# A change to a kernel

A Trainium2 kernel in raw Bass. Each change is traced through the code before it is run; then its result is given, and at the end why.

## The inputs

From the reference program:

~~~python
kernel_name = 'mk_macaron_d4_jaxref_r8_82cc13'
~~~

The reference program's inputs, by name, type and shape:

~~~text
L0_attn_x: float32 [2, 512, 256]
L0_attn_q_w: float32 [256, 256]
L0_attn_k_w: float32 [256, 256]
L0_attn_v_w: float32 [256, 256]
L0_attn_g_w: float32 [256, 256]
L0_attn_out_w: float32 [256, 256]
L0_attn_fc1_w: float32 [256, 1024]
L0_attn_fc1_b: float32 [1024]
L0_attn_fc2_w: float32 [1024, 256]
L0_attn_fc2_b: float32 [256]
L0_attn_retn_norm_w: float32 [256]
L0_attn_final_norm_w: float32 [256]
L0_ffn_wg_router: float32 [32, 256]
L0_ffn_w_gate: float32 [32, 256, 176]
L0_ffn_w_up: float32 [32, 256, 176]
L0_ffn_w_down: float32 [32, 176, 256]
L0_ffn_ws_gate: float32 [256, 352]
L0_ffn_ws_up: float32 [256, 352]
L0_ffn_ws_down: float32 [352, 256]
L1_attn_Wq: float32 [256, 256]
L1_attn_bq: float32 [256]
L1_attn_Wk: float32 [256, 256]
L1_attn_bk: float32 [256]
L1_attn_Wv: float32 [256, 256]
L1_attn_bv: float32 [256]
L1_attn_Wo: float32 [256, 256]
L1_attn_bo: float32 [256]
L1_attn_Wi: float32 [256, 1]
L1_attn_bi: float32 [1]
L1_ffn_weight: float32 [256, 256]
L1_ffn_bias: float32 [256]
L2_attn_W_in: float32 [256, 1288]
L2_attn_conv_w: float32 [768, 4]
L2_attn_conv_b: float32 [768]
L2_attn_dt_bias: float32 [8]
L2_attn_A_log: float32 [8]
L2_attn_D_param: float32 [8]
L2_attn_norm_w: float32 [512]
L2_attn_W_out: float32 [512, 256]
L2_ffn_wg: float32 [256, 8]
L2_ffn_W: float32 [8, 256, 256]
L2_ffn_b: float32 [8, 256]
L3_attn_in_proj_w: float32 [256, 8512]
L3_attn_conv_w: float32 [4352, 4]
L3_attn_conv_b: float32 [4352]
L3_attn_dt_bias: float32 [64]
L3_attn_A_log: float32 [64]
L3_attn_D_param: float32 [64]
L3_attn_norm_w: float32 [4096]
L3_attn_out_proj_w: float32 [4096, 256]
L3_ffn_gate_w: float32 [8, 256]
L3_ffn_w1: float32 [8, 256, 176]
L3_ffn_w2: float32 [8, 176, 256]
L3_ffn_w3: float32 [8, 256, 176]
L3_ffn_sw1: float32 [256, 176]
L3_ffn_sw2: float32 [176, 256]
L3_ffn_sw3: float32 [256, 176]
~~~

## The kernel

This version passes the check below. Parts that the changes do not touch are left out, as marked.

~~~python
from contextlib import ExitStack
from itertools import chain
import concourse.bass as bass
from concourse import mybir
ALU = mybir.AluOpType
ACT = mybir.ActivationFunctionType
F32 = mybir.dt.float32
F32R = mybir.dt.float32r
BF16 = mybir.dt.bfloat16
U32 = mybir.dt.uint32
AX = mybir.AxisListType.X
ALL_STAGES = ["moe0", "ret", "moe0", "bin", "attn", "bin", "moe2", "ssd2", "moe2", "moe3", "ssd3", "moe3"]
STAGES = ALL_STAGES
EPS = 1e-5
NT = 8
WP, GU = 1248, 736
CAP = 384
MAIN = 256
SLOTS = 32 * CAP
ROWS = SLOTS + 32 * 1024
class Lane:
    def __init__(self, sem):
        self.sem, self.n, self.items, self.seen = sem, 0, [], {}
    def wait(self, *toks):
        for t in toks:
            if t is None:
                continue
            if isinstance(t, list):
                self.wait(*t)
                continue
            sem, val = t
            if val > self.seen.get(sem.name, 0):
                self.seen[sem.name] = val
                self.items.append((None, sem, val))
    def __call__(self, fn, *toks, inc=True):
        self.wait(*toks)
        if inc:
            self.n += 1
        self.items.append((fn, self.sem if inc else None, 1))
        return (self.sem, self.n)
    def dma(self, out, in_, sem, *toks):
        self.wait(*toks)
        sem.count += 16
        self.items.append((lambda e: e.dma_start(out, in_), sem.sem, 16))
        return (sem.sem, sem.count)
    def tok(self):
        return (self.sem, self.n)
    def unless_zero(self, flag, part):
        self.items.append((part, flag, None))
    def emit(self, eng):
        for fn, sem, val in self.items:
# ... lines 52 to 62 left out
class DmaSem:
    def __init__(self, sem):
        self.sem, self.count = sem, 0
class Slot:
    def __init__(self, ap):
        self.ap, self.free, self.toks = ap, [], []
class Ring:
    def __init__(self, aps):
        self.slots, self.i = [Slot(a) for a in aps], 0
    def take(self):
        for _ in self.slots:
            s = self.slots[self.i % len(self.slots)]
            self.i += 1
            if s.free is not None:
                s.toks, s.free = s.free, None
                return s
        raise ValueError("every buffer is in use")
def pipeline(gens, width, every=1, newest=False):
    gens, live, n = list(gens), [], 0
    while gens or live:
        if gens and len(live) < width and n % every == 0:
            live.append(gens.pop(0))
        n += 1
        done = [g for g in (live[::-1] if newest else live) if next(g, "end") == "end"]
        live = [g for g in live if g not in done]
def build(nc, D, out):
    ctx = ExitStack()
    with ctx:
        def sb(name, shape, dt=F32):
            return ctx.enter_context(nc.sbuf_tensor(name, shape, dt))
        def newsem(name):
            return ctx.enter_context(nc.semaphore(name))
        def dsem(name):
            return DmaSem(newsem(name))
        PE, V, A, G, SP = (Lane(newsem(n)) for n in ("s_pe", "s_v", "s_a", "s_g", "s_sp"))
        banks = [ctx.enter_context(nc.psum_tensor(f"ps{i}", [128, 512], F32)) for i in range(8)]
        PS = Ring([b[:, :] for b in banks])
        X = sb("X", [128, NT, 256])
# ... lines 101 to 104 left out
        striB, onesB = triB[:, 0, :], triB[:, 1, :]
# ... lines 106 to 111 left out
        NWORK, NWT = 13768, 25328
        views = {}
        def region(name, n, cut=None):
            with ExitStack() as over:
                views[name] = [(lo, hi, over.enter_context(nc.sbuf_tensor(f"{name}_r{lo}", [128, hi - lo], F32R)))
                               for lo, hi in ([(0, cut), (cut, n)] if cut else [(0, n)])]
            return sb(name, [128, n])[:, :]
        ering = region("ering", 5 * WP).rearrange("p (a b) -> p a b", a=5)
        work = region("work", NWORK)
        CUT = 17296
        wt = region("wt", NWT, CUT)
        H = region("H", NT * 256).rearrange("p (t d) -> p t d", t=NT)
        hT = region("hT", 2048).rearrange("p (c n) -> p c n", c=2)
        ERING = Ring([ering[:, i, :] for i in range(5)])
        top = {"work": 0, "wt": 0}
        def carve(region, shape):
            n = 1
            for s in shape:
# ... lines 130 to 139 left out
            return a
        def W(*shape):
            return carve("work", shape)
        def tt(L, o, a, b, op, *toks):
            return L(lambda e: e.tensor_tensor(o, a, b, op), *toks)
        def ts(L, o, a, s1, s2, op0, op1, *toks):
            if op1 is None:
                return L(lambda e: e.tensor_scalar(o, a, s1, None, op0), *toks)
            return L(lambda e: e.tensor_scalar(o, a, s1, s2, op0, op1), *toks)
        def stt(o, a, s, b, op0, op1, *toks):
            return V(lambda e: e.scalar_tensor_tensor(out=o, in0=a, scalar=s, in1=b, op0=op0, op1=op1), *toks)
        def red(o, a, op, *toks):
            return V(lambda e: e.tensor_reduce(o, a, AX, op), *toks)
        def rcp(o, a, *toks):
            return V(lambda e: e.reciprocal(o, a), *toks)
        def act(o, a, f, *toks, bias=None, scale=None, accum=None):
            kw = {}
            if bias is not None:
                kw["bias"] = bias
            if scale is not None:
                kw["scale"] = scale
            if accum is not None:
                kw["accum_out"] = accum
            return A(lambda e: e.activation(o, a, f, **kw), *toks)
        def mm(o, l, r, start, stop, *toks, inc=False):
            return PE(lambda e: e.matmul(o, l, r, start=start, stop=stop, skip_group_check=True), *toks, inc=inc)
        def tr(o, a, *toks, inc=False):
            return PE(lambda e: e.transpose(o, a, ident), *toks, inc=inc)
        def rnd(a):
            for lo, hi, t in views[a.tensor.name]:
                if lo <= a.offset < hi:
                    ap = [list(x) for x in a.ap]
                    assert a.offset + sum((n - 1) * abs(st) for st, n in ap[1:]) < hi
                    ap[0][0] = hi - lo
                    return bass.AP(tensor=t, offset=a.offset - lo, ap=ap)
        def f32(a):
            return rnd(a).bitcast(F32)
        def mm3(o, l, r, start, stop, *toks, inc=False):
            l, r = [rnd(x) for x in l], [rnd(x) for x in r]
            mm(o, l[0], r[0], start, False, list(toks))
            mm(o, l[0], r[1], False, False)
            return mm(o, l[1], r[0], False, stop, inc=inc)
        def mmx(o, l, r, *args, **kw):
            return (mm3 if isinstance(l, tuple) else mm)(o, l, r, *args, **kw)
        def each(f, x):
            return tuple(f(a) for a in x) if isinstance(x, tuple) else f(x)
        flip = [0]
        def evac(o, ps, *toks):
            flip[0] ^= 1
            if flip[0]:
                return act(o, ps, ACT.Copy, *toks)
            return V(lambda e: e.tensor_copy(o, ps), *toks)
        def bc(ap, shape):
            return ap.to_broadcast(shape)
        s_c = dsem("s_c")
# ... lines 195 to 202 left out
        for L in (PE, A, G, V):
            L.wait(V.tok(), t_cst)
        used = set(STAGES)
        wts, wtok = {}, {}
        pending = []
        def load(key, names):
            sem = dsem("s_w_" + key)
            todo = []
            for n, shape, bcast in names:
                a = carve("wt", shape)
                src = D[n]
                if bcast:
                    src = src.partition_broadcast(128)
                wts[n] = a
                todo.append((a, src))
            wtok[key] = (sem.sem, 16 * len(todo))
            pending.append((sem, todo))
        def issue():
            sem, todo = pending.pop(0)
            for a, src in todo:
                SP.dma(a, src, sem)
        def issue_all():
            while pending:
                issue()
        xready = [[t_x]] * NT
        def norm_a(t):
            k = V(lambda e: e.bn_stats(lst[:, t, :], X[:, t, :]), xready[t])
            k = V(lambda e: e.bn_aggr(lmv[:, t, :], lst[:, t, :]), k)
            return act(lrs[:, 0, t:t + 1], lmv[:, t, 1:2], ACT.Sqrt, k, bias=epsc[:, 0:1])
        def norm_b(t, dst, k):
            k = rcp(lrs[:, 1, t:t + 1], lrs[:, 0, t:t + 1], k)
            return ts(V, dst[:, t, :], X[:, t, :], lmv[:, t, 0:1], lrs[:, 1, t:t + 1], ALU.subtract, ALU.mult, k)
        def turn(dst, t, src, tok, scale=None):
            b = PS.take()
            for c in range(2):
                last = tr(b.ap[:, c * 128:(c + 1) * 128], src[:, c * 128:(c + 1) * 128], b.toks, tok, inc=(c == 1))
            if scale is None:
                k = evac(dst[:, :, tile_cols(t)], b.ap[:, 0:256].rearrange("p (c n) -> p c n", c=2), last)
            else:
                for c in range(2):
                    k = act(dst[:, c, tile_cols(t)], b.ap[:, c * 128:(c + 1) * 128], ACT.Identity, last,
                            scale=scale[:, c:c + 1])
            b.free = [k]
            return k
        def tail(t, hk, tk):
            k = norm_a(t)
            yield
            hk[t] = norm_b(t, H, k)
            yield
            tk[t] = turn(hT, t, H[:, t, :], hk[t])
        def finish(t):
            if eager:
                yield from tail(t, n_hk, n_tk)
        class Steps:
            def __init__(self):
                self.live = []
            def step(self):
                self.live = [g for g in self.live if next(g, "end") != "end"]
            def drain(self):
                while self.live:
                    self.step()
        def tile_cols(t):
            return slice(t * 128, (t + 1) * 128)
        def halve(t, tok):
            hi, lo = H[:, t, :].rearrange("p (c n) -> p c n", c=2), hT[:, :, tile_cols(t)]
            k = act(rnd(hi), lo, ACT.Copy, t_hT[t])
            return tt(V, rnd(lo), lo, f32(hi), ALU.subtract, k, tok)
        def route(key, E, K, softmax, gain):
            wr = wts[key + "_wr"]
            b = PS.take()
            for t in range(NT):
                for c in range(2):
                    last = mm(b.ap[:, t * E:(t + 1) * E], hT[:, c, tile_cols(t)], wr[:, c, :], c == 0, c == 1,
                              b.toks, t_hT[t], wtok[key], inc=(c == 1))
            lg = b.ap[:, 0:NT * E].rearrange("p (t e) -> p t e", e=E)
            s, s2, sel, cw = W(NT, E), W(NT, E), W(NT, E), W(NT, E)
            sm = W(4, NT)
            top8 = W(NT, 8)
            if softmax:
                k = red(sm[:, 0, :], lg, ALU.max, last)
                k = tt(V, s, lg, bc(sm[:, 0, :].unsqueeze(2), [128, NT, E]), ALU.subtract, k)
                b.free = [k]
                k = act(s2, s, ACT.Exp, k)
                k = red(sm[:, 1, :], s2, ALU.add, k)
                k = rcp(sm[:, 2, :], sm[:, 1, :], k)
                k = tt(V, s, s2, bc(sm[:, 2, :].unsqueeze(2), [128, NT, E]), ALU.mult, k)
            else:
                k = act(s, lg, ACT.Sigmoid, last)
                b.free = [k]
            for t in range(NT):
                V(lambda e, t=t: e.max(top8[:, t, :], s[:, t, :]), k)
            k = V.tok()
            if K > 1:
                k = red(sm[:, 1, :], top8[:, :, 0:K], ALU.add, k)
                k = ts(V, sm[:, 1, :], sm[:, 1, :], 1e-20, None, ALU.add, None, k)
                k = rcp(sm[:, 2, :], sm[:, 1, :], k)
            k = V(lambda e: e.memset(top8[:, :, K:8], -1.0), k)
            for t in range(NT):
                V(lambda e, t=t: e.match_replace(s2[:, t, :], top8[:, t, :], s[:, t, :], -1.0), k)
            k = ts(V, sel, s2, 0.0, None, ALU.is_lt, None, V.tok())
            k = tt(V, cw, s, sel, ALU.mult, k)
            if K > 1:
                k = tt(V, cw, cw, bc(sm[:, 2, :].unsqueeze(2), [128, NT, E]), ALU.mult, k)
            if gain != 1.0:
                k = ts(V, cw, cw, gain, None, ALU.mult, None, k)
            return cw, sel, k
        def load_expert(src, e):
            s = ERING.take()
            i = ERING.slots.index(s)
            return s, SP.dma(s.ap, src[e], esem[i], s.toks)
        def parts(w):
            return gate_up(each(lambda a: a[:, 0:GU], w)), down_rows(each(lambda a: a[:, GU:WP], w))
        def gate_up(w):
            return each(lambda a: a.rearrange("p (c f) -> p c f", c=2), w)
        def down_rows(w):
            return each(lambda a: a.rearrange("p (c d) -> p c d", c=2), w)
        def halve_expert(s, tk, whr, cut=slice(0, WP), by=G):
            h, w = whr.take(), s.ap[:, cut]
            k = act(rnd(h.ap), w, ACT.Copy, tk, h.toks)
            return h, (h.ap, w), tt(by, rnd(w), w, f32(h.ap), ALU.subtract, k)
        def swiglu(wgu, tk, a, a_toks, src, cols, sg, *toks):
            n = cols.stop - cols.start
            bg, bx, bu = PS.take(), PS.take(), PS.take()
# ... lines 326 to 347 left out
            return [k1, k2]
        def down(o, wd, a, cols, *toks, inc=True):
            mmx(o, each(lambda x: x[:, 0, cols], a), each(lambda x: x[:, 0, :], wd), True, False, list(toks))
            return mmx(o, each(lambda x: x[0:48, 1, cols], a), each(lambda x: x[0:48, 1, :], wd), False, True, inc=inc)
        def dense_up(w, tk, aT, sg, src=None, *toks):
            a = aT.take()
            if src is None:
                src = lambda c, cols: hT[:, c, cols]
            done = [swiglu(parts(w)[0], tk, a.ap, a.toks, src, slice(h * 512, h * 512 + 512), sg, t_hT, *toks) for h in range(2)]
            return a, done
# ... lines 358 to 375 left out
        def stage_moe3():
# ... lines 377 to 388 left out
            halves.append(halve_expert(*slots[1], whr))
            def rows(c, cols):
                t = cols.start // 128
                return H[:, t:t + 4, c * 128:(c + 1) * 128], hT[:, c, cols]
            def up(e):
                h, w, k = halves[e]
                return dense_up(w, k, aT, sg, rows, klo)
# ... lines 396 to 402 left out
                halves[e][0].free = [PE.tok()]
                if e + 4 < 9:
                    slots.append(load_expert(src, e + 4))
                prev = nxt
            end.drain()
            more.free = [PE.tok()]
        def indirect(out, out_off, in_, in_off, sem, *toks):
            def at(ap):
                return None if ap is None else bass.IndirectOffsetOnAxis(ap=ap, axis=0)
            G.wait(*toks)
            sem.count += 16
            G.items.append((lambda e: e.indirect_dma_start(out=out, out_offset=at(out_off), in_=in_,
                                                           in_offset=at(in_off)), sem.sem, 16))
            return (sem.sem, sem.count)
        def stage_moe0():
            nonlocal t_fill, t_yfill
            zeros = bc(zero[:, :].unsqueeze(1), [128, 32, 256])
            def slot_rows(a, i):
                return a[0:SLOTS, :].rearrange("(e s) d -> s e d", s=CAP)[i * 128:i * 128 + 128, :, :]
            src = D["moe0_w"]
            order = [32, 33] + list(range(32))
            slots = {}
            for e in order[0:4]:
                slots[e] = load_expert(src, e)
            if t_fill is None:
                kz = V(lambda e: e.memset(zero[:, :], 0.0))
                for i in range(MAIN // 128):
                    t_fill = SP.dma(slot_rows(xe, i), zeros, s_fill, kz)
                t_yfill = SP.dma(slot_rows(ye, MAIN // 128), zeros, s_yfill, kz)
                issue_all()
            cw, sel, k = route("moe0", 32, 6, True, 1.0)
            kcw = k
            selB, preB = W(NT, 16).bitcast(BF16), W(NT, 16).bitcast(BF16)
            k = V(lambda e: e.tensor_copy(selB, sel), k)
            k0 = V(lambda e: e.memset(preB[:, 0, :], 0.0))
            k = [k, k0]
            for t in range(1, NT):
                k = tt(V, preB[:, t, :], preB[:, t - 1, :], selB[:, t - 1, :], ALU.add, k)
            b = PS.take()
            mm(b.ap[:, 0:256], striB, selB.rearrange("p t e -> p (t e)"), True, False, b.toks, k)
            last = mm(b.ap[:, 0:256], onesB, preB.rearrange("p t e -> p (t e)"), False, True, inc=True)
            for t in range(NT):
                lcnt = mm(b.ap[:, 256:288], onesB, selB[:, t, :], False, t == NT - 1, inc=True)
            pos = b.ap[:, 0:256].rearrange("p (t e) -> p t e", e=32)
            keep, code = W(NT, 32), W(NT, 32)
            k1 = ts(V, keep, pos, float(CAP), None, ALU.is_lt, None, lcnt)
            k = tt(V, code, pos, bc(ecap[:, 0:32].unsqueeze(1), [128, NT, 32]), ALU.add, lcnt)
            most, over = W(1), W(1).bitcast(U32)
            km = red(most, b.ap[:, 256:288], ALU.max, lcnt)
            b.free = [k, km]
            km = ts(V, most, most, float(MAIN), None, ALU.is_gt, None, km)
            kover = V(lambda e: e.tensor_copy(over, most), km)
            drop = ecap[:, 32:288].rearrange("p (t e) -> p t e", e=32)
            k = tt(V, code, code, drop, ALU.subtract, k)
            k = tt(V, code, code, keep, ALU.mult, k, k1)
            k = tt(V, code, code, drop, ALU.add, k)
            kcode = tt(V, code, code, sel, ALU.mult, k)
            top = W(NT, 8)
            for t in range(NT):
                V(lambda e, t=t: e.max(top[:, t, :], code[:, t, :]), kcode)
            put, pf = W(NT, 6).bitcast(U32), W(NT, 6)
            k = ts(V, pf, top[:, :, 0:6], -1.0, None, ALU.add, None, V.tok())
            kput = V(lambda e: e.tensor_copy(put, pf), k)
            oG, s_of = Lane(newsem(f"s_og{si}")), dsem(f"s_of{si}")
            kf = oG.dma(slot_rows(xe, MAIN // 128), zeros, s_of, t_xe)
            oG.wait(kf)
            G.wait(kover)
            G.unless_zero(over[0:1, 0:1], oG)
            for t in range(NT):
                for i in range(6):
                    t_put = indirect(xe, put[:, t, i:i + 1], H[:, t, :], None, s_put, kput, hk, t_fill, t_xe)
            k = ts(V, pf, pf, float(SLOTS - 1), None, ALU.min, None, kput)
            kget = V(lambda e: e.tensor_copy(get[:, :, :], pf), k)
            eq = W(NT, 32)
            k = tt(V, cw, cw, keep, ALU.mult, kcw, k1)
            for i in range(6):
                k = tt(V, eq, code, bc(top[:, :, i:i + 1], [128, NT, 32]), ALU.is_equal, k, kcode)
                k = tt(V, eq, eq, cw, ALU.mult, k)
                k = red(wk[:, :, i], eq, ALU.add, k)
            kwk = ts(V, wk[:, :, :], wk[:, :, :], 0.5, None, ALU.mult, None, k)
            nj = MAIN // 128
            aD = Ring([W(2, 1024)])
            aT = Ring([(aD.slots[0].ap[:, :, i * 256:i * 256 + MAIN], aD.slots[0].ap[:, :, 512 + i * 256:512 + i * 256 + MAIN])
                       for i in range(2)])
            sgs = W(4, 512)
            sg = Ring([sgs[:, i, :] for i in range(4)])
# ... lines 489 to 493 left out
            def load_x(e):
                s = xs.take()
                j = xs.slots.index(s)
                xq.append((s, SP.dma(s.ap, xe[e * CAP:e * CAP + MAIN, :].rearrange("(j p) d -> p j d", p=128),
                                     s_xs[j], s.toks, t_put)))
            def expert(e):
                s, tk = slots[e]
                h, w, kw = gu[e] if e in gu else halve_expert(s, tk, wgr, slice(0, GU))
                x_, tx = xq[e]
                xt = xT.take()
                hi, lo = xt.ap
                b = PS.take()
                p = b.ap[:, 0:2 * MAIN].rearrange("p (c n) -> p c n", c=2)
                for c in range(2):
                    for j in range(nj):
                        last = tr(p[:, c, j * 128:(j + 1) * 128], x_.ap[:, j, c * 128:(c + 1) * 128], b.toks, tx,
                                  inc=(c == 1 and j == nj - 1))
                k = act(rnd(hi), p, ACT.Copy, last, xt.toks)
                kx = tt(V, rnd(lo), p, f32(hi), ALU.subtract, k, t_first)
                b.free = [kx]
                x_.free = [last]
                if e + 4 < 32:
                    load_x(e + 4)
                yield
                a = aT.take()
                done = swiglu(gate_up(w), kw, a.ap, [a.toks, t_first], lambda c, cols: (hi[:, c, :], lo[:, c, :]),
                              slice(0, MAIN), sg, kx)
                xt.free, h.free = [PE.tok()], [PE.tok()]
                h, w, kw = dn[e] if e in dn else halve_expert(s, tk, wdr, slice(GU, WP))
                yield
                o = yo.take()
                ko = []
                for js in (range(nj),):
                    b = PS.take()
                    for j in js:
                        last = down(b.ap[:, (j % 2) * 256:(j % 2) * 256 + 256], down_rows(w), a.ap, slice(j * 128, j * 128 + 128),
                                    b.toks, done, kw)
                    k = evac(o.ap[:, js[0]:js[-1] + 1, :], b.ap[:, 0:256 * len(js)].rearrange("p (j d) -> p j d", d=256),
                             last, o.toks)
                    b.free = [k]
                    ko.append(k)
                a.free = [last]
                s.free, h.free = [last], [last]
                i = yo.slots.index(o)
                o.free = [SP.dma(ye[e * CAP:e * CAP + MAIN, :].rearrange("(j p) d -> p j d", p=128), o.ap, s_ye[i], ko,
                                 t_get)]
                if e + 6 < len(order):
                    n = order[e + 6]
                    slots[n] = load_expert(src, n)
# ... lines 543 to 554 left out
            s_ow, s_ox, s_oy = (dsem(f"s_o{n}{si}") for n in ("w", "x", "y"))
            flat = sgs.rearrange("p a b -> p (a b)")
            slot = Slot(flat[:, 0:WP])
            wgu, wd = parts(slot.ap)
            q1, q2 = flat[:, WP:WP + 128], flat[:, WP + 128:WP + 256]
            ox, oxT, oa, oy = xs.slots[0].ap[:, 0, :], xT.slots[0].ap[0], aT.slots[0].ap[0], yo.slots[0].ap[:, 0, :]
            before_ = [t_yfill] + [L.tok() for L in (PE, V, A)]
            for L in part.values():
                L.wait(before_)
            kd = ky = None
            for e in range(32):
                rows = slice(e * CAP + MAIN, e * CAP + MAIN + 128)
                tw = oSP.dma(slot.ap, src[e], s_ow, kd)
                tx = oSP.dma(ox, xe[rows, :], s_ox, t_put)
                oPE.wait(tw, tx, ky)
                for c in range(2):
                    k = oPE(lambda n, c=c: n.transpose(banks[0][:, c * 128:c * 128 + 128], ox[:, c * 128:c * 128 + 128],
                                                       ident))
                k = oA(lambda n: n.activation(oxT[:, :, 0:128], banks[0][:, 0:256].rearrange("p (c n) -> p c n", c=2),
                                              ACT.Copy), k)
                oPE.wait(k)
                for i, (lo, hi) in enumerate(((0, 128), (256, 368), (128, 256))):
                    for c in range(2):
                        k = oPE(lambda n, i=i, lo=lo, hi=hi, c=c: n.matmul(
                            banks[1 + i][0:hi - lo, 0:128], wgu[:, c, lo:hi], oxT[:, c, 0:128], start=(c == 0),
                            stop=(c == 1), skip_group_check=True))
                oA.wait(k)
                oA(lambda n: n.activation(q1, banks[1][:, 0:128], ACT.Silu))
                k = oA(lambda n: n.activation(q2[0:48, :], banks[2][0:48, 0:128], ACT.Silu))
                oV.wait(k)
                oV(lambda n: n.tensor_tensor(oa[:, 0, 0:128], q1, banks[3][:, 0:128], ALU.mult))
                k = oV(lambda n: n.tensor_tensor(oa[0:48, 1, 0:128], q2[0:48, :], banks[2][64:112, 0:128], ALU.mult))
                oPE.wait(k)
                oPE(lambda n: n.matmul(banks[4][:, 0:256], oa[:, 0, 0:128], wd[:, 0, :], start=True, stop=False,
                                       skip_group_check=True))
                kd = oPE(lambda n: n.matmul(banks[4][:, 0:256], oa[0:48, 1, 0:128], wd[0:48, 1, :], start=False,
                                            stop=True, skip_group_check=True))
                ky = oV(lambda n: n.tensor_copy(oy, banks[4][:, 0:256]), kd, (s_oy.sem, s_oy.count))
                ky = [ky, oSP.dma(ye[rows, :], oy, s_oy, ky, t_get)]
            oSP.wait(ky)
            for L, p in ((PE, oPE), (V, oV), (A, oA), (SP, oSP)):
                L.wait(kover)
                L.unless_zero(over[0:1, 0:1], p)
            t_join = SP.dma(joined, zero[0:1, 0:1], s_join)
            for L in (PE, V, A, SP, G):
                L.wait(t_join)
            for e in range(4):
                load_x(e)
            pipeline([expert(e) for e in range(32)], 3, 1, True)
            t_ye = [t_yfill] + [(x.sem, x.count) for x in s_ye]
            t_er = [s.free for s in ERING.slots]
            gb = Ring([ering.rearrange("p a b -> p (a b)")[:, i * 256:(i + 1) * 256] for i in range(NGB)])
            t_xe[:] = [PE.tok()]
            def combine(t):
                got = []
                for i in range(6):
                    s = gb.take()
                    got.append((s, indirect(s.ap, None, ye, get[:, t, i:i + 1], s_gb[gb.slots.index(s)], kget, t_ye,
                                            t_er, s.toks)))
                for i, (s, kg) in enumerate(got):
                    xready[t] = [stt(X[:, t, :], s.ap, wk[:, t, i:i + 1], X[:, t, :], ALU.mult, ALU.add, kg, xready[t],
                                     kwk)]
                    s.free = xready[t]
                t_get[:] = [(x.sem, x.count) for x in s_gb]
                if t == NT - 1:
                    for s in ERING.slots:
                        s.free = [t_get[:], xready[t]]
            for t in range(NT):
                before[t] = combine
        t_fill = t_yfill = None
        t_get, t_xe = [], []
        NGB = 9
        get, wk = sb("get", [128, NT, 6], U32), sb("wk", [128, NT, 6])
        xe = nc.dram_tensor("xe", (ROWS, 256), F32).ap()
        ye = nc.dram_tensor("ye", (SLOTS, 256), F32).ap()
        ecap, zero = sb("ecap", [128, 288]), sb("zero", [128, 256])
        V.wait(SP.dma(ecap[:, :], D["ecap"], dsem("s_ecap")))
        s_fill, s_put, s_ye = dsem("s_fill"), dsem("s_put"), [dsem(f"s_ye{i}") for i in range(2)]
        joined = nc.dram_tensor("joined", (1, 1), F32).ap()
        s_join, s_yfill = dsem("s_join"), dsem("s_yfill")
        s_xs, s_gb = [dsem(f"s_xs{i}") for i in range(4)], [dsem(f"s_gb{i}") for i in range(NGB)]
        def stage_moe2():
            w, bias = wts["moe2_w"], wts["moe2_b"]
            whi, wlo, kw = W(8, 2, 256), W(8, 2, 256), []
            for e in range(8):
# ... lines 640 to 714 left out
        def stage_ret():
            tw = wtok["ret"]
            rr = W(6, NT)
            def rms_a(i, t, junk, src, k):
                k = act(junk, src, ACT.Square, k, accum=rr[:, 3 * i, t:t + 1])
                return act(rr[:, 3 * i + 1, t:t + 1], rr[:, 3 * i, t:t + 1], ACT.Sqrt, k, bias=epsc[:, 0:1],
                           scale=1.0 / 256)
            def rms_b(i, t, dst, src, k):
                k = rcp(rr[:, 3 * i + 2, t:t + 1], rr[:, 3 * i + 1, t:t + 1], k)
                return ts(V, dst, src, rr[:, 3 * i + 2, t:t + 1], None, ALU.mult, None, k)
# ... lines 725 to 917 left out
            t_lm = SP.dma(Lm, D["before"], dsem("s_lm"), stage_start)
# ... lines 919 to 1109 left out
        def stage_ssd(key, di, nh):
# ... lines 1111 to 1149 left out
            BT, CT = pick((2, 512)), pick((2, 512))
# ... lines 1151 to 1158 left out
            def cols(b_):
                return slice(b_ * 512, b_ * 512 + 512)
            def conv(p, last, ci, o, toks):
                k = act(o, p, ACT.Identity, last, toks, scale=cw[:, ci, 3:4], bias=cb[:, ci:ci + 1])
                for s in (1, 2, 3):
                    k = stt(o[:, s:512], p[:, 0:512 - s], cw[:, ci, 3 - s:4 - s], o[:, s:512], ALU.mult, ALU.add, k)
                return k
# ... lines 1166 to 1196 left out
            def load_g(g, part):
                w = gw.setdefault(g, {})
                if key == "ssd2":
                    w["xz"] = (None, wts["ssd2_wg"][:, 0:2048].rearrange("p (c n) -> p c n", c=2), tw)
                    w["out"] = (None, wts["ssd2_wg"][:, 2048:3072].rearrange("p (c n) -> p c n", c=4), tw)
                    return
                ring, sems, lo, hi = (gring, gsem, 0, 2048) if part == "xz" else (oring, osem, 2048, 3072)
                s = ring.take()
                src = D["ssd3_wg"][g][:, lo:hi].rearrange("p (c n) -> p c n", c=2 if part == "xz" else 4)
                w[part] = (s, s.ap, SP.dma(s.ap, src, sems[ring.slots.index(s)], s.toks, stage_start))
            def split(w, hi, free, tok):
                k = act(rnd(hi), w, ACT.Copy, free, tok)
                return tt(V, rnd(w), w, f32(hi), ALU.subtract, k)
            def wpart(g, i):
                return gw[g]["xz"][1][:, :, i * 512:(i + 1) * 512]
            def split_x(g):
                gw[g]["kx"] = split(wpart(g, 0), xhi, xfree, gw[g]["xz"][2])
            def split_z(g):
                gw[g]["kz"] = split(wpart(g, 1), zhi, zfree, gw[g]["xz"][2])
            def split_o(g):
                _, wo, tok = gw[g]["out"]
                s = wohi.take()
                for q in range(4):
                    k = act(rnd(s.ap[:, q, :]), wo[:, q, :], ACT.Copy, s.toks, tok,
                            scale=nw[:, g * 4 + q:g * 4 + q + 1])
                for q in range(4):
                    k1 = stt(rnd(wo[:, q, :]), wo[:, q, :], nw[:, g * 4 + q:g * 4 + q + 1], f32(s.ap[:, q, :]), ALU.mult,
                             ALU.subtract, k)
                gw[g].update(wo=wo, wohi=s, ko=k1)
# ... lines 1226 to 1234 left out
                def xq(q):
                    b = PS.take()
                    qs = slice(q * 128, (q + 1) * 128)
                    for c in range(2):
                        last = mm3(b.ap, (xhi[:, c, qs], wx[:, c, qs]),
                                   (H[:, 4 * b_:4 * b_ + 4, c * 128:(c + 1) * 128], hT[:, c, cols(b_)]),
                                   c == 0, c == 1, b.toks, w["kx"], klo[4 * b_:4 * b_ + 4], inc=(c == 1))
                    k = conv(b.ap, last, g * 4 + q, xc[:, q, :], xc_free)
                    b.free = [k]
                    return k, last
                def zc(c4):
                    b = PS.take()
                    t = 4 * b_ + c4
                    for c in range(2):
                        last = mm3(b.ap, (H[:, t, c * 128:(c + 1) * 128], hT[:, c, tile_cols(t)]),
                                   (zhi[:, c, :], wz[:, c, :]), c == 0, c == 1, b.toks, w["kz"], klo[t],
                                   inc=(c == 1))
                    k = act(J["sz"].ap[:, c4, :], b.ap, ACT.Silu, last, J["sz"].toks)
                    b.free = [k]
                    J["kz"].append(k)
                    return last
                def xt(c4):
                    b = PS.take()
                    for q in range(4):
                        last = tr(b.ap[:, q * 128:(q + 1) * 128], xc[:, q, tile_cols(c4)], b.toks, kxc, inc=(q == 3))
                    k = act(J["xt"].ap[:, c4, :], b.ap, ACT.Copy, last, J["xt"].toks)
                    b.free = [k]
                    J["kx"].append(k)
                    return last
# ... lines 1264 to 1296 left out
            def unit(J, c4):
# ... lines 1298 to 1301 left out
                for u in range(2):
                    for part in (dAh, dAl):
                        M_ = Mr.take()
# ... lines 1305 to 1309 left out
                E_ = Er.take()
# ... lines 1311 to 1453 left out
            for L in (A, V, G, PE):
                L.wait(kpre)
            units = [(J, c4) for J in jobs for c4 in range(4)]
            live, nxt, used_up = [], None, False
# ... lines 1458 to 1482 left out
            for x in spare:
                x.free = [[L.tok() for L in (PE, V, A, G)]]
        def ssd_load(key, di, nh, wg):
            load(key, [(key + "_wdt", (2, nh), 0), (key + "_wbc", (2, 256), 0), (key + "_cw", (di // 128 + 2, 4), 0),
                       (key + "_cb", (di // 128 + 2,), 0), (key + "_nw", (di // 128,), 0), (key + "_dtb", (nh,), 1),
                       (key + "_Al", (nh,), 1), (key + "_D", (nh,), 1)] + wg)
# ... lines 1489 to 1518 left out
        before = [lambda t: None] * NT
        n_hk, n_tk = [None] * NT, [None] * NT
        for si, name in enumerate(STAGES):
            nxt = STAGES[si + 1] if si + 1 < len(STAGES) else None
            lazy = name in ("ret", "bin") and (si == 0 or STAGES[si - 1] == "moe0")
            if si == 0 and not lazy:
                eager = True
                pipeline([finish(t) for t in range(NT)], 4)
            hk, t_hT = n_hk, n_tk
            n_hk, n_tk = [None] * NT, [None] * NT
            eager = nxt is not None and name != "moe0"
            stage_start = [L.tok() for L in (PE, V, A, G)]
            for L in (PE, V, A, G):
                L.wait(stage_start, wtok[name])
            top["work"] = 0
            if name == "moe0":
# ... lines 1535 to 1562 left out
        for t in range(NT):
            SP.dma(od[:, t, :], X[:, t, :], s_out, xready[t])
        SP.wait((s_out.sem, s_out.count))
        block = ctx.enter_context(nc.Block())
        @block.sync
        def _(e):
            SP.emit(e)
        @block.tensor
        def _(e):
            PE.emit(e)
        @block.vector
        def _(e):
            V.emit(e)
        @block.scalar
        def _(e):
            A.emit(e)
        @block.gpsimd
        def _(e):
            G.emit(e)
def tables():
# ... lines 1583 to 1592 left out
    tok = np.arange(4)[None, :, None] * 128 + p[:, None, None]
    c["before"] = (np.arange(512)[None, None, :] < tok).astype(np.float32)
    ang = np.repeat(1.0 / 10000.0 ** np.linspace(0.0, 1.0, 8), 2).astype(np.float32)
    pos = np.arange(512, dtype=np.float32)
# ... lines 1597 to 1605 left out
    def lay(tab, f):
        return (f[:, :, None] * tab[:, None, :]).reshape(512, 256)
# ... lines 1608 to 1611 left out
    G = np.zeros((128, 4, 4))
# ... lines 1613 to 1617 left out
def layout(I):
    import numpy as np
    o = dict(tables())
    def rows(w):
        k = w.shape[0] // 128
        return w.reshape(k, 128, -1).transpose(1, 0, 2)
    def cols(v):
        return v.reshape(-1, 128).T
    def swiglu(g, u, d):
        n = g.shape[0]
        a = np.zeros((n, 128, WP), np.float32)
        gu = np.zeros((n, 128, 2, 368), np.float32)
        g, u = (w.reshape(n, 2, 128, 176).transpose(0, 2, 1, 3) for w in (g, u))
        gu[..., 0:128], gu[..., 128:256] = g[..., 0:128], u[..., 0:128]
        gu[..., 256:304], gu[..., 320:368] = g[..., 128:176], u[..., 128:176]
        a[:, :, 0:736] = gu.reshape(n, 128, 736)
        a[:, :, 736:992] = d[:, 0:128, :]
        a[:, 0:48, 992:WP] = d[:, 128:176, :]
        return a
# ... lines 1637 to 1656 left out
    def pad_heads(w):
        a = np.zeros((w.shape[0], 16, 32), np.float32)
        a[:, :, 0:16] = w.reshape(-1, 16, 16)
        return a.reshape(-1, 512)
# ... lines 1661 to 1670 left out
    for key, pre, di, nh, wi, wo in (("ssd2", "L2_attn_", 512, 8, "W_in", "W_out"),
                                     ("ssd3", "L3_attn_", 4096, 64, "in_proj_w", "out_proj_w")):
# ... lines 1673 to 1687 left out
def kernel(**inputs):
    import numpy as np
    import concourse.bacc as bacc
    from concourse.bass_utils import run_bass_kernel_spmd as run
    arrays = layout({k: np.asarray(v) for k, v in inputs.items()})
    nc = bacc.Bacc("TRN2", target_bir_lowering=False, num_devices=1)
    D = {n: nc.dram_tensor("in_" + n, a.shape, mybir.dt.from_np(a.dtype), kind="ExternalInput").ap()
         for n, a in arrays.items()}
    out = nc.dram_tensor("out_0", (2, 512, 256), F32, kind="ExternalOutput").ap()
    build(nc, D, out)
    r = run(nc, [{"in_" + n: a for n, a in arrays.items()}], core_ids=[0])
    return r.results[0]["out_0"]
~~~

## The check

Each version is built for the chip and then run in the instruction-level simulator with its race detector on. The run must end, and the outputs must be finite and agree with the reference within bounds. A version can fail by a data race, a semaphore race, a deadlock, NaN or inf, wrong values, a read of memory that it has not written, or a refusal by the build. The simulator fills memory that was never written with NaN and refuses most reads of bytes that still belong to an earlier tile.

## Change 1, to the kernel above

~~~diff
--- before.py
+++ after.py
@@ -15,6 +15,7 @@
 NT = 8
 WP, GU = 1248, 736
 CAP = 384
+HALF = 4
 MAIN = 256
 SLOTS = 32 * CAP
 ROWS = SLOTS + 32 * 1024
@@ -250,6 +251,9 @@
             hk[t] = norm_b(t, H, k)
             yield
             tk[t] = turn(hT, t, H[:, t, :], hk[t])
+            if nxt == "moe0" and all(tk[0:HALF]) and not halves:
+                yield
+                halves.append(Half(0, hk, tk))
         def finish(t):
             if eager:
                 yield from tail(t, n_hk, n_tk)
@@ -267,13 +271,14 @@
             hi, lo = H[:, t, :].rearrange("p (c n) -> p c n", c=2), hT[:, :, tile_cols(t)]
             k = act(rnd(hi), lo, ACT.Copy, t_hT[t])
             return tt(V, rnd(lo), lo, f32(hi), ALU.subtract, k, tok)
-        def route(key, E, K, softmax, gain):
+        def route(key, E, K, softmax, gain, tiles=range(8), ready=None, W=W):
             wr = wts[key + "_wr"]
+            NT = len(tiles)
             b = PS.take()
             for t in range(NT):
                 for c in range(2):
-                    last = mm(b.ap[:, t * E:(t + 1) * E], hT[:, c, tile_cols(t)], wr[:, c, :], c == 0, c == 1,
-                              b.toks, t_hT[t], wtok[key], inc=(c == 1))
+                    last = mm(b.ap[:, t * E:(t + 1) * E], hT[:, c, tile_cols(tiles[t])], wr[:, c, :], c == 0, c == 1,
+                              b.toks, (ready or t_hT)[tiles[t]], wtok[key], inc=(c == 1))
             lg = b.ap[:, 0:NT * E].rearrange("p (t e) -> p t e", e=E)
             s, s2, sel, cw = W(NT, E), W(NT, E), W(NT, E), W(NT, E)
             sm = W(4, NT)
@@ -406,80 +411,116 @@
                 prev = nxt
             end.drain()
             more.free = [PE.tok()]
-        def indirect(out, out_off, in_, in_off, sem, *toks):
+        def indirect(out, out_off, in_, in_off, sem, *toks, lane=G):
             def at(ap):
                 return None if ap is None else bass.IndirectOffsetOnAxis(ap=ap, axis=0)
-            G.wait(*toks)
+            lane.wait(*toks)
             sem.count += 16
-            G.items.append((lambda e: e.indirect_dma_start(out=out, out_offset=at(out_off), in_=in_,
+            lane.items.append((lambda e: e.indirect_dma_start(out=out, out_offset=at(out_off), in_=in_,
                                                            in_offset=at(in_off)), sem.sem, 16))
             return (sem.sem, sem.count)
+        def slot_rows(a, i):
+            return a[0:SLOTS, :].rearrange("(e s) d -> s e d", s=CAP)[i * 128:i * 128 + 128, :, :]
+        def fill():
+            kz = V(lambda e: e.memset(zero[:, :], 0.0))
+            for i in range(MAIN // 128):
+                t_fill[:] = [SP.dma(slot_rows(xe, i), zeros, s_fill, kz)]
+            t_yfill.append(SP.dma(slot_rows(ye, MAIN // 128), zeros, s_yfill, kz))
+        class Half:
+            def __init__(self, h, hk, tk):
+                tiles = range(h * HALF, NT if h else HALF)
+                n, cols = len(tiles), slice(tiles[0], tiles[-1] + 1)
+                top = [0]
+                def W(*shape):
+                    o, size = top[0], 1
+                    for x in shape:
+                        size *= x
+                    top[0] += size
+                    assert top[0] <= WP
+                    a = ering[:, 4, o:o + size]
+                    if len(shape) > 1:
+                        a = a.rearrange("p (a b) -> p a b", a=shape[0])
+                    return a
+                base, puts, putM = W(16).bitcast(BF16), W(NT, 6).bitcast(U32), W(HALF, 6).bitcast(U32)
+                put = puts[:, cols, :]
+                if h == 0:
+                    V.wait(ERING.slots[4].free, t_xe)
+                    ERING.slots[4].free = None
+                    V(lambda e: e.memset(base, 0.0))
+                self.puts = put
+                cw, sel, k = route("moe0", 32, 6, True, 1.0, tiles, tk, W)
+                kcw = k
+                selB, preB = W(n, 16).bitcast(BF16), W(n, 16).bitcast(BF16)
+                k = V(lambda e: e.tensor_copy(selB, sel), k)
+                k = [k, V(lambda e: e.tensor_copy(preB[:, 0, :], base), V.tok())]
+                for t in range(1, n):
+                    k = tt(V, preB[:, t, :], preB[:, t - 1, :], selB[:, t - 1, :], ALU.add, k)
+                b = PS.take()
+                mm(b.ap[:, 0:n * 32], striB, selB.rearrange("p t e -> p (t e)"), True, False, b.toks, k)
+                lcnt = mm(b.ap[:, 0:n * 32], onesB, preB.rearrange("p t e -> p (t e)"), False, True, inc=True)
+                if h:
+                    mm(b.ap[:, 256:288], onesB, base, False, False)
+                    for t in range(n):
+                        lcnt = mm(b.ap[:, 256:288], onesB, selB[:, t, :], False, t == n - 1, inc=True)
+                pos = b.ap[:, 0:n * 32].rearrange("p (t e) -> p t e", e=32)
+                keep, code = W(n, 32), W(n, 32)
+                if h:
+                    km = red(most, b.ap[:, 256:288], ALU.max, lcnt, t_join)
+                    km = ts(V, most, most, float(MAIN), None, ALU.is_gt, None, km)
+                    self.kover = V(lambda e: e.tensor_copy(over, most), km)
+                else:
+                    k = tt(V, base, preB[:, n - 1, :], selB[:, n - 1, :], ALU.add, lcnt)
+                drop = ecap[:, 32:288].rearrange("p (t e) -> p t e", e=32)[:, cols, :]
+                k = tt(V, code, pos, bc(ecap[:, 0:32].unsqueeze(1), [128, n, 32]), ALU.add, lcnt)
+                kd = tt(V, code, code, drop, ALU.subtract, k)
+                codes, topc, pf = W(n, 32), W(n, 8), W(n, 6)
+                def places(limit, o, kd):
+                    k1 = ts(V, keep, pos, float(limit), None, ALU.is_lt, None, lcnt)
+                    k = tt(V, codes, code, keep, ALU.mult, kd, k1)
+                    k = tt(V, codes, codes, drop, ALU.add, k)
+                    k = tt(V, codes, codes, sel, ALU.mult, k)
+                    for t in range(n):
+                        V(lambda e, t=t: e.max(topc[:, t, :], codes[:, t, :]), k)
+                    k = ts(V, pf, topc[:, :, 0:6], -1.0, None, ALU.add, None, V.tok())
+                    return V(lambda e: e.tensor_copy(o, pf), k)
+                def scatter(rows, *toks):
+                    for t in range(n):
+                        for i in range(6):
+                            indirect(xe, rows[:, t, i:i + 1], H[:, tiles[t], :], None, s_put, list(toks), hk, t_fill)
+                if h:
+                    kput = places(CAP, put, kd)
+                    oG, self.s_of = Lane(newsem(f"s_og{si}")), dsem(f"s_of{si}")
+                    oG.wait(oG.dma(slot_rows(xe, MAIN // 128), zeros, self.s_of, (s_put.sem, s_put.count), t_fill))
+                    for t in range(HALF):
+                        for i in range(6):
+                            indirect(xe, puts[:, t, i:i + 1], H[:, t, :], None, self.s_of, lane=oG)
+                    G.wait(self.kover)
+                    G.unless_zero(over[0:1, 0:1], oG)
+                    scatter(put, kput)
+                else:
+                    kput = places(MAIN, putM, kd)
+                    scatter(putM, kput, t_xe)
+                    kput = places(CAP, put, [kd, kput])
+                b.free = [V.tok()]
+                k = ts(V, pf, pf, float(SLOTS - 1), None, ALU.min, None, kput)
+                self.kget = V(lambda e: e.tensor_copy(get[:, cols, :], pf), k, t_get)
+                eq = code
+                k = tt(V, cw, cw, keep, ALU.mult, kcw, kput)
+                for i in range(6):
+                    k = tt(V, eq, codes, bc(topc[:, :, i:i + 1], [128, n, 32]), ALU.is_equal, k)
+                    k = tt(V, eq, eq, cw, ALU.mult, k)
+                    k = red(wk[:, cols, i], eq, ALU.add, k)
+                self.kwk = ts(V, wk[:, cols, :], wk[:, cols, :], 0.5, None, ALU.mult, None, k)
         def stage_moe0():
-            nonlocal t_fill, t_yfill
-            zeros = bc(zero[:, :].unsqueeze(1), [128, 32, 256])
-            def slot_rows(a, i):
-                return a[0:SLOTS, :].rearrange("(e s) d -> s e d", s=CAP)[i * 128:i * 128 + 128, :, :]
             src = D["moe0_w"]
             order = [32, 33] + list(range(32))
             slots = {}
             for e in order[0:4]:
-                slots[e] = load_expert(src, e)
-            if t_fill is None:
-                kz = V(lambda e: e.memset(zero[:, :], 0.0))
-                for i in range(MAIN // 128):
-                    t_fill = SP.dma(slot_rows(xe, i), zeros, s_fill, kz)
-                t_yfill = SP.dma(slot_rows(ye, MAIN // 128), zeros, s_yfill, kz)
+                slots[e] = early.pop(e, None) or load_expert(src, e)
+            if si == 0:
                 issue_all()
-            cw, sel, k = route("moe0", 32, 6, True, 1.0)
-            kcw = k
-            selB, preB = W(NT, 16).bitcast(BF16), W(NT, 16).bitcast(BF16)
-            k = V(lambda e: e.tensor_copy(selB, sel), k)
-            k0 = V(lambda e: e.memset(preB[:, 0, :], 0.0))
-            k = [k, k0]
-            for t in range(1, NT):
-                k = tt(V, preB[:, t, :], preB[:, t - 1, :], selB[:, t - 1, :], ALU.add, k)
-            b = PS.take()
-            mm(b.ap[:, 0:256], striB, selB.rearrange("p t e -> p (t e)"), True, False, b.toks, k)
-            last = mm(b.ap[:, 0:256], onesB, preB.rearrange("p t e -> p (t e)"), False, True, inc=True)
-            for t in range(NT):
-                lcnt = mm(b.ap[:, 256:288], onesB, selB[:, t, :], False, t == NT - 1, inc=True)
-            pos = b.ap[:, 0:256].rearrange("p (t e) -> p t e", e=32)
-            keep, code = W(NT, 32), W(NT, 32)
-            k1 = ts(V, keep, pos, float(CAP), None, ALU.is_lt, None, lcnt)
-            k = tt(V, code, pos, bc(ecap[:, 0:32].unsqueeze(1), [128, NT, 32]), ALU.add, lcnt)
-            most, over = W(1), W(1).bitcast(U32)
-            km = red(most, b.ap[:, 256:288], ALU.max, lcnt)
-            b.free = [k, km]
-            km = ts(V, most, most, float(MAIN), None, ALU.is_gt, None, km)
-            kover = V(lambda e: e.tensor_copy(over, most), km)
-            drop = ecap[:, 32:288].rearrange("p (t e) -> p t e", e=32)
-            k = tt(V, code, code, drop, ALU.subtract, k)
-            k = tt(V, code, code, keep, ALU.mult, k, k1)
-            k = tt(V, code, code, drop, ALU.add, k)
-            kcode = tt(V, code, code, sel, ALU.mult, k)
-            top = W(NT, 8)
-            for t in range(NT):
-                V(lambda e, t=t: e.max(top[:, t, :], code[:, t, :]), kcode)
-            put, pf = W(NT, 6).bitcast(U32), W(NT, 6)
-            k = ts(V, pf, top[:, :, 0:6], -1.0, None, ALU.add, None, V.tok())
-            kput = V(lambda e: e.tensor_copy(put, pf), k)
-            oG, s_of = Lane(newsem(f"s_og{si}")), dsem(f"s_of{si}")
-            kf = oG.dma(slot_rows(xe, MAIN // 128), zeros, s_of, t_xe)
-            oG.wait(kf)
-            G.wait(kover)
-            G.unless_zero(over[0:1, 0:1], oG)
-            for t in range(NT):
-                for i in range(6):
-                    t_put = indirect(xe, put[:, t, i:i + 1], H[:, t, :], None, s_put, kput, hk, t_fill, t_xe)
-            k = ts(V, pf, pf, float(SLOTS - 1), None, ALU.min, None, kput)
-            kget = V(lambda e: e.tensor_copy(get[:, :, :], pf), k)
-            eq = W(NT, 32)
-            k = tt(V, cw, cw, keep, ALU.mult, kcw, k1)
-            for i in range(6):
-                k = tt(V, eq, code, bc(top[:, :, i:i + 1], [128, NT, 32]), ALU.is_equal, k, kcode)
-                k = tt(V, eq, eq, cw, ALU.mult, k)
-                k = red(wk[:, :, i], eq, ALU.add, k)
-            kwk = ts(V, wk[:, :, :], wk[:, :, :], 0.5, None, ALU.mult, None, k)
+            first, second = halves.pop(), Half(1, hk, t_hT)
+            kover, t_put = second.kover, (s_put.sem, s_put.count)
             nj = MAIN // 128
             aD = Ring([W(2, 1024)])
             aT = Ring([(aD.slots[0].ap[:, :, i * 256:i * 256 + MAIN], aD.slots[0].ap[:, :, 512 + i * 256:512 + i * 256 + MAIN])
@@ -558,7 +599,7 @@
             wgu, wd = parts(slot.ap)
             q1, q2 = flat[:, WP:WP + 128], flat[:, WP + 128:WP + 256]
             ox, oxT, oa, oy = xs.slots[0].ap[:, 0, :], xT.slots[0].ap[0], aT.slots[0].ap[0], yo.slots[0].ap[:, 0, :]
-            before_ = [t_yfill] + [L.tok() for L in (PE, V, A)]
+            before_ = t_yfill + [(second.s_of.sem, second.s_of.count)] + [L.tok() for L in (PE, V, A)]
             for L in part.values():
                 L.wait(before_)
             kd = ky = None
@@ -595,13 +636,14 @@
             for L, p in ((PE, oPE), (V, oV), (A, oA), (SP, oSP)):
                 L.wait(kover)
                 L.unless_zero(over[0:1, 0:1], p)
-            t_join = SP.dma(joined, zero[0:1, 0:1], s_join)
+            t_join[:] = [SP.dma(joined, zero[0:1, 0:1], s_join, t_yfill)]
             for L in (PE, V, A, SP, G):
                 L.wait(t_join)
             for e in range(4):
                 load_x(e)
+            ERING.slots[4].free = [first.kwk, second.kwk, t_put]
             pipeline([expert(e) for e in range(32)], 3, 1, True)
-            t_ye = [t_yfill] + [(x.sem, x.count) for x in s_ye]
+            t_ye = t_yfill + [(x.sem, x.count) for x in s_ye]
             t_er = [s.free for s in ERING.slots]
             gb = Ring([ering.rearrange("p a b -> p (a b)")[:, i * 256:(i + 1) * 256] for i in range(NGB)])
             t_xe[:] = [PE.tok()]
@@ -609,19 +651,20 @@
                 got = []
                 for i in range(6):
                     s = gb.take()
-                    got.append((s, indirect(s.ap, None, ye, get[:, t, i:i + 1], s_gb[gb.slots.index(s)], kget, t_ye,
+                    got.append((s, indirect(s.ap, None, ye, get[:, t, i:i + 1], s_gb[gb.slots.index(s)], second.kget, t_ye,
                                             t_er, s.toks)))
                 for i, (s, kg) in enumerate(got):
                     xready[t] = [stt(X[:, t, :], s.ap, wk[:, t, i:i + 1], X[:, t, :], ALU.mult, ALU.add, kg, xready[t],
-                                     kwk)]
+                                     second.kwk)]
                     s.free = xready[t]
                 t_get[:] = [(x.sem, x.count) for x in s_gb]
                 if t == NT - 1:
                     for s in ERING.slots:
-                        s.free = [t_get[:], xready[t]]
+                        if s.free is not None:
+                            s.free = [t_get[:], xready[t]]
             for t in range(NT):
                 before[t] = combine
-        t_fill = t_yfill = None
+        t_fill, t_yfill, t_join, halves, early = [], [], [], [], {}
         t_get, t_xe = [], []
         NGB = 9
         get, wk = sb("get", [128, NT, 6], U32), sb("wk", [128, NT, 6])
@@ -630,6 +673,8 @@
         ecap, zero = sb("ecap", [128, 288]), sb("zero", [128, 256])
         V.wait(SP.dma(ecap[:, :], D["ecap"], dsem("s_ecap")))
         s_fill, s_put, s_ye = dsem("s_fill"), dsem("s_put"), [dsem(f"s_ye{i}") for i in range(2)]
+        zeros = bc(zero[:, :].unsqueeze(1), [128, 32, 256])
+        most, over = sb("most", [128, 1])[:, :], sb("over", [128, 1], U32)[:, :]
         joined = nc.dram_tensor("joined", (1, 1), F32).ap()
         s_join, s_yfill = dsem("s_join"), dsem("s_yfill")
         s_xs, s_gb = [dsem(f"s_xs{i}") for i in range(4)], [dsem(f"s_gb{i}") for i in range(NGB)]
@@ -1522,8 +1567,12 @@
             nxt = STAGES[si + 1] if si + 1 < len(STAGES) else None
             lazy = name in ("ret", "bin") and (si == 0 or STAGES[si - 1] == "moe0")
             if si == 0 and not lazy:
-                eager = True
+                eager, nxt = True, name
+                if name == "moe0":
+                    early.update((e, load_expert(D["moe0_w"], e)) for e in (32, 33))
+                    fill()
                 pipeline([finish(t) for t in range(NT)], 4)
+                nxt = STAGES[si + 1] if si + 1 < len(STAGES) else None
             hk, t_hT = n_hk, n_tk
             n_hk, n_tk = [None] * NT, [None] * NT
             eager = nxt is not None and name != "moe0"
~~~

### Trace

1. Hunks in order.
- `HALF = 4`.
- `tail` gains a block that may `yield` and append `Half(0, hk, tk)`.
- `route` gains `tiles`, `ready`, `W`.
- `indirect` gains `lane`.
- `fill` and `Half` replace the routing part of `stage_moe0`. Scratch moves from `work` to `ering[:, 4]`. DMA semaphores incremented there are `s_put`, `s_of`, `s_fill`, `s_yfill`.
- `stage_moe0` takes `early` slots and pops `halves`.
- `before_` gains `s_of`, `t_join` becomes a list, and slot 4 is handed back before the expert pipeline.
- `combine` uses `second.kget` and `second.kwk`, with a guard on `s.free`.
- `zeros`, `most`, `over` become persistent.
- At `si == 0`, `nxt = name`, two early expert loads and `fill()` precede the pipeline.

2. Does the scratch fit slot 4 and keep what must survive? Sizes for n=4: base 16, puts 48, putM 24 (88); four route arrays 512 (600); sm 16, top8 32 (648); selB and preB 128 (776); keep and code 256 (1032); codes 128, topc 32, pf 24 (1216). `assert top[0] <= WP` holds at 1248. Both halves start at offset 0, so `base` and `puts` carry over at the same address, and half 1 reserves `putM` but does not write it. The first half's offsets stay intact while DMAs read them.

3. Is `Half(0)` built twice at `si == 0`? Width is 4 and one generator joins per trip. Tile 3 makes its turn on trip 5, sees `all(tk[0:4])` and yields. On trip 6 the live order is 3, 4, 5, 6; tile 3 resumes and appends first, then tile 4 finds `halves` non-empty. One Half results. Tiles 6 and 7 of `hk` are still None there, and `wait` skips None.

4. Can the early route deadlock at `si == 0`? PE waits for `wtok["moe0"]`, which `issue_all()` puts on SP later in program order at the latest. SP ahead of it holds expert loads with empty tokens and fills waiting for `kz`. `kz` is queued on V before the norms and needs nothing from PE. No cycle appears.

5. Are the counts right? Half 0 ends with `base = preB[n-1] + selB[n-1]`; half 1 copies it into `preB[:, 0]`, so positions continue. The first matmul starts the bank. By the Trainium skill's PSUM page a start clears the written bits of the whole bank for the quadrants written, so the `[256:288]` group, opened with `start=False`, overwrites and then adds `base` plus four tiles. `b.free = [V.tok()]` follows the last `pos` read.

6. Does the overflow path double-write unsafely? Half 0 scatters with limit 256, placing the rest in its drop rows. `oG` zero-fills rows 256 to 383 after `(s_put.sem, s_put.count)`, waits for s_of at 16, then repeats 24 puts (s_of reaches 400). G's second scatter comes after that conditional part. Rewritten rows follow the first scatter's full count; `before_` waits for 400. These semaphore values are each met by one set of increments.

7. Slot 4 hand-back: V finished with `second.kwk`, the DMA offset reads are covered by `t_put`, and `oG`'s reads come before `t_join` through `oSP`'s wait on `before_`. The take order is 32, 33 in slots 0, 1, then experts 0, 1 in slots 2, 3; slot 4 is skipped because its `free` is None. Expert loads 2 and 3 are in omitted lines.

8. `over` is rewritten in the second moe0 after `t_join` and after `stage_start`, so old flag reads have ended. `get[:, cols]` waits for `t_get`; `wk` is rewritten by V behind V tokens later than the combines' reads. The gather buffers use 9*256 = 2304 columns, inside slots 0 and 1 (2496). The new [128,1] tensors are small, but the SBUF total cannot be formed with declarations omitted.

9. Who else enters `tail`? The new test reads the build-wide `nxt`, not the identity of the lists passed in. `tail(t, hk, tk)` takes its destination lists as arguments, while its one printed caller, `finish`, passes `n_hk, n_tk`. For `ret`, `si == 1`, `lazy` is true since the previous stage is moe0, and moe0 ran with `eager` false. Hence ret's own input norm into `H` and `hT` must be produced within ret after `before[t] = combine`. That code is left out. The list parameters fit a call `tail(t, hk, t_hT)` there, though no printed line proves it.

10. Consequence if it does: in ret `nxt == "moe0"`, so once ret's input tile 3 is turned, `all(tk[0:4])` is true and `halves` is empty (the first moe0 popped it). `Half(0)` then routes ret's input rather than ret's output. Its 24 DMAs read `H[:, 0..3]` on G and increment `s_put`. Ret's later `finish` calls reach `norm_b(t, H, k)`, whose V write waits only for `k`. The waits on `s_put` are in moe0's `oG`, `oSP`, `load_x` and the slot hand-back, all after that write. Nothing orders the DMA read of H before V's overwrite. G queue order does not help: the Trainium skill's DMA page makes the full completion semaphore the ordering. `finish` would then find `halves` non-empty and never build the right Half, so values would also be stale.

11. Does another line close this? `not halves` prevents a second Half, not an early one. `eager` is tested in `finish`, not in `tail`. The `combine` guard `if s.free is not None` allows slot 4 to be taken before tile 7's combine, which agrees with an early Half but also with ret finishing tiles 0 to 3 first. No printed condition separates input norms from output norms.

12. If the omitted code does its norms without `tail`, `Half(0)` in ret comes from `finish`. H tiles 0 to 3 are then final until the next moe0 ends, and steps 2 to 8 leave no printed fault; the riskiest access is the early scatter from H, closed by `t_put` in `load_x`.

13. Weighing: the remaining places close or rest on omitted lines. The one open fault is the unqualified `nxt == "moe0"` in a helper parameterised over both sets of lists. It would first show as an unordered scatter read of H against `norm_b`'s write, with wrong routing behind it. The forecast is a data race, held with moderate confidence because the front's call is unseen.

Verdict before the run: it fails with a data race (chance of passing: 42 in 100).

### Result

The version passed the check.

## Why change 1 passed

A near version failed with a semaphore race:

~~~text
SemaphoreRace: Pool (I-24178) waits for semaphore $113 s_fill >= 16, which can be met by SP (I-60) (incremented it to 16) and also by SP (I-61) (incremented it to 32): on hardware the wait may pass after either.
~~~

From that version to this one:

~~~diff
--- before.py
+++ after.py
@@ -425,5 +425,5 @@
             kz = V(lambda e: e.memset(zero[:, :], 0.0))
             for i in range(MAIN // 128):
-                t_fill.append(SP.dma(slot_rows(xe, i), zeros, s_fill, kz))
+                t_fill[:] = [SP.dma(slot_rows(xe, i), zeros, s_fill, kz)]
             t_yfill.append(SP.dma(slot_rows(ye, MAIN // 128), zeros, s_yfill, kz))
         class Half:
~~~

The closest place is `fill`. `MAIN // 128` is 256/128 = 2, so SP issues two fills of `xe` behind the same `kz`, with no wait between them, and both increment `s_fill`: their tokens are 16 and 32. `t_fill[:] = [SP.dma(slot_rows(xe, i), zeros, s_fill, kz)]` keeps only the last token, so `Lane.wait` emits `s_fill >= 32`, which needs both full increments. The kernel before the change had the same protection, since `t_fill = SP.dma(...)` overwrote its value.

The near version's `append` left both tokens in the list. `Lane.wait` walks a list in order, and 16 exceeds `seen`'s 0, so it emitted `>= 16` and then `>= 32`. The message says that the first can be met by SP (I-60) or SP (I-61). The Pool wait likely comes from `scatter` or `oG`, which both take `t_fill`; the message does not say which.

The deciding rule comes from the message, and the Trainium skill's DMA page supports it: with two DMAs in flight on one semaphore, early increments of the second can fill the first's count. The wait for 32 right behind would still have guarded the data; a chip run of that is not run. `t_yfill.append` is safe from this, because `fill` adds one token on `s_yfill`.

The trace in hindsight. Step 13 went wrong. Steps 9 and 10 left it open whether ret's input norms call `tail(t, hk, t_hT)`, yet step 13 counted that call as an open fault and rested the forecast on it. The only printed caller is `yield from tail(t, n_hk, n_tk)` in `finish`, under `if eager:`; step 12 had already found no fault on that footing, and a parameter list does not prove a second caller.

No step tested the token list in `t_fill`. Step 4 mentioned the fills only for deadlock, and step 6's claim that "These semaphore values are each met by one set of increments" never reached `s_fill`. The loop over `range(MAIN // 128)`, the assignment to `t_fill[:]` and the order of `Lane.wait` show that 32 is the sole value awaited.

Step 3's trips hold when counted from 0. When `Half(0)` is built, though, tile 3 resumes ahead of tile 5, so `hk[5]` is None as well as `hk[6]` and `hk[7]`; this is harmless, since the half reads tiles 0 to 3.

To carry over. When a change turns a single DMA token into a list, check how many tokens of one semaphore the list holds and which values the wait helper emits: for unordered DMAs sharing a semaphore, only the total should be awaited.
